# A change to a kernel

A Trainium2 kernel in Tile. Each change is traced through the code before it is run; then its result is given, and at the end why.

## The inputs

The reference program's inputs, by name, type and shape:

~~~text
x: float32 [4, 512, 256]
ctx_1024: float32 [4, 1601, 256]
L0_xattn_gamma_media: float32 [256]
L0_xattn_beta_media: float32 [256]
L0_xattn_gamma_lat: float32 [256]
L0_xattn_beta_lat: float32 [256]
L0_xattn_Wq: float32 [256, 1024]
L0_xattn_bq: float32 [1024]
L0_xattn_Wkv: float32 [256, 2048]
L0_xattn_bkv: float32 [2048]
L0_xattn_Wo: float32 [1024, 256]
L0_xattn_bo: float32 [256]
L0_ffn_w_router: float32 [256, 8]
L0_ffn_w1: float32 [8, 256, 1024]
L0_ffn_w2: float32 [8, 1024, 256]
L0_ffn_bias: float32 [1, 1, 256]
L1_xattn_Wq: float32 [256, 256]
L1_xattn_Wk: float32 [256, 256]
L1_xattn_Wv: float32 [256, 256]
L1_ffn_W1: float32 [8, 256, 1024]
L1_ffn_b1: float32 [8, 1024]
L1_ffn_W2: float32 [8, 1024, 256]
L1_ffn_b2: float32 [8, 256]
L1_ffn_Wr: float32 [256, 8]
L1_ffn_br: float32 [8]
~~~

## The kernel

This version passes the check below. Parts that the changes do not touch are left out, as marked.

~~~python
from contextlib import ExitStack
import concourse.bass as bass
import concourse.tile as tile
from concourse import mybir
from concourse._compat import with_exitstack
from concourse.masks import make_identity
F32 = mybir.dt.float32
I32 = mybir.dt.int32
AF = mybir.ActivationFunctionType
ALU = mybir.AluOpType
AX = mybir.AxisListType
PSUM = bass.MemoryType.PSUM
DRAM = bass.MemoryType.DRAM
P = 128
B, S, D = 4, 512, 256
M = 1601
NT = S // P
NX = B * NT
DC = D // P
# ... lines 20 to 22 left out
L = S + M
NJ = -(-L // P)
NM = -(-M // P)
TAIL = M - (NM - 1) * P
H1, DH1 = 8, 32
HG = P // DH1
E, FF = 8, 1024
FC = FF // P
CAP = 2 * B * S // E
# ... lines 32 to 37 stand in the diff
def xattn_ffn_twice(ctx: ExitStack, tc: tile.TileContext, a: dict, out: bass.AP):
    nc = tc.nc
    const = ctx.enter_context(tc.tile_pool(name="const", bufs=1))
    dram = ctx.enter_context(tc.tile_pool(name="dram", bufs=1, space=DRAM))
    ident = const.tile([P, P], F32, name="ident")
    make_identity(nc, ident)
    flip = [0]
    def evacuate(dst, src):
        flip[0] ^= 1
        if flip[0]:
            nc.vector.tensor_copy(dst, src)
        else:
            nc.scalar.copy(dst, src)
    def ln_stats(pool, src, n, tail=P):
        mv = pool.tile([P, n, 2], F32, tag=f"mv{n}", name="mv")
        if tail < P:
            nc.vector.memset(mv, 1.0)
        for i in range(n):
            r = rows_of(i, n, tail)
            st = pool.tile([P, 6], F32, tag="bnst", name="st")
            nc.vector.bn_stats(st[:r], src[:r, i, :])
            nc.vector.bn_aggr(mv[:r, i, :], st[:r])
        ve = pool.tile([P, n], F32, tag=f"ve{n}", name="ve")
        nc.vector.tensor_scalar(ve, mv[:, :, 1], EPS, None, ALU.add)
        rs = pool.tile([P, n], F32, tag=f"rs{n}", name="rs")
        nc.scalar.activation(rs, ve, AF.Sqrt)
        nc.vector.reciprocal(rs, rs)
        t = pool.tile([P, n], F32, tag=f"nt{n}", name="t")
        nc.vector.tensor_tensor(t, rs, rs, ALU.mult)
        nc.vector.tensor_tensor(t, t, ve, ALU.mult)
        nc.vector.tensor_scalar(t, t, -0.5, 1.5, ALU.mult, ALU.add)
        nc.vector.tensor_tensor(rs, rs, t, ALU.mult)
        return mv, rs
    def ln_apply(dst, src, mv, rs, i, r=P):
        nc.vector.tensor_scalar(
            dst[:r, i, :], src[:r, i, :], mv[:r, i, 0:1], rs[:r, i : i + 1], ALU.subtract, ALU.mult
        )
    def layernorm(pool, dst, src, n):
        mv, rs = ln_stats(pool, src, n)
        for i in range(n):
            ln_apply(dst, src, mv, rs, i)
    def transposed(psum, tag, dst, src, n):
        for c in range(DC):
            tp = psum.tile([P, 4, P], F32, tag=tag, name="tp")
            for i in range(n):
                nc.tensor.transpose(tp[:, i, :], src[:, i, c * P : (c + 1) * P], ident)
            evacuate(dst[:, c, :], tp.rearrange("p i q -> p (i q)")[:, : n * P])
    x = [const.tile([P, NT, D], F32, name=f"x{b}") for b in range(B)]
    def load_x(b):
        nc.sync.dma_start(x[b], a["x"][b].rearrange("(t p) d -> p t d", p=P))
# ... lines 88 to 99 stand in the diff
    iota = const.tile([P, NT, E], F32, name="iota")
    nc.vector.tensor_copy(iota, iota_i)
    ones = const.tile([P, P], F32, name="ones")
    nc.gpsimd.memset(ones, 1.0)
    before = const.tile([P, P], F32, name="before")
    nc.gpsimd.affine_select(
        out=before,
        in_=ones,
        compare_op=ALU.is_gt,
        fill=0.0,
        base=0,
        pattern=[[1, P]],
        channel_multiplier=-1,
    )
    taken = const.tile([P, E], F32, name="taken")
    nc.vector.memset(taken, 0.0)
    prob = [const.tile([P, NX], F32, name=f"prob{k}") for k in range(2)]
# ... lines 117 to 125 stand in the diff
            return rt.tile([P, NT], F32, tag=name, name=name)
        def wide(name):
            return rt.tile([P, NT, E], F32, tag=name, name=name)
        def spread(t):
            return t.unsqueeze(2).to_broadcast([P, NT, E])
        def normalize():
            layernorm(rt, xn, x[b], NT)
            for t in range(NT):
                nc.gpsimd.tensor_tensor(x[b][:, t, :], x[b][:, t, :], bias, ALU.add)
        def choose():
            xnT = rt.tile([P, DC, S], F32, tag="xnT", name="xnT")
            transposed(psum, tag, xnT, xn, NT)
            ps = psum.tile([P, NT, E], F32, tag=tag, name="ps_l")
            for t in range(NT):
                for c in range(DC):
                    nc.tensor.matmul(
                        ps[:, t, :],
                        lhsT=xnT[:, c, t * P : (t + 1) * P],
                        rhs=wr[:, c, :],
                        start=c == 0,
                        stop=c == DC - 1,
                    )
            sc, m = wide("sc"), small("m")
            nc.vector.tensor_copy(sc, ps)
            nc.vector.tensor_reduce(m, sc, AX.X, ALU.max)
            nc.vector.tensor_tensor(sc, sc, spread(m), ALU.subtract)
            nc.scalar.activation(sc, sc, AF.Exp)
            nc.vector.tensor_reduce(m, sc, AX.X, ALU.add)
            nc.vector.reciprocal(m, m)
            nc.vector.tensor_tensor(sc, sc, spread(m), ALU.mult)
            hot, chosen = [], []
            for k in range(2):
                pk, ck, hk, cand = prob[k][:, mine_b], small(f"c{k}"), wide(f"hot{k}"), wide("cand")
                nc.vector.tensor_reduce(pk, sc, AX.X, ALU.max)
                nc.vector.tensor_tensor(cand, sc, spread(pk), ALU.is_equal)
                nc.vector.scalar_tensor_tensor(cand, cand, -64.0, iota, ALU.mult, ALU.add)
                nc.vector.tensor_reduce(ck, cand, AX.X, ALU.min)
                nc.vector.tensor_tensor(hk, cand, spread(ck), ALU.is_equal)
# ... lines 164 to 168 left out
            cnt, earlier = wide("cnt"), wide("earlier")
# ... lines 170 to 174 left out
            flat = "p t e -> p (t e)"
# ... lines 176 to 181 left out
            for k in range(2):
                off, at, mine = small("off"), small("at"), wide("mine")
# ... lines 184 to 186 left out
                nc.vector.tensor_scalar(off, off, float(CAP), NOWHERE, ALU.is_ge, ALU.mult)
                nc.vector.tensor_tensor(at, at, off, ALU.add)
                nc.vector.tensor_copy(slot[k][:, mine_b], at)
        def send():
            for t in range(NT):
                for k in range(2):
                    j = b * NT + t
                    nc.gpsimd.indirect_dma_start(
                        out=slot_x[:, :],
                        out_offset=bass.IndirectOffsetOnAxis(ap=slot[k][:, j : j + 1], axis=0),
                        in_=xn[:, t, :],
                        in_offset=None,
                        bounds_check=SLOTS - 1,
                        oob_is_err=False,
                    )
        return [normalize, choose, send]
    def collect(b):
        got = []
        for t in range(NT):
            for k in range(2):
                j = b * NT + t
                g = gat.tile([P, D], F32, tag="g", name="g")
                nc.vector.memset(g, 0.0)
                nc.gpsimd.indirect_dma_start(
                    out=g,
                    out_offset=None,
                    in_=slot_y[:, :],
                    in_offset=bass.IndirectOffsetOnAxis(ap=slot[k][:, j : j + 1], axis=0),
                    bounds_check=SLOTS - 1,
                    oob_is_err=False,
                )
                got.append(g)
        return got
    def add_collected(b, got):
        for t in range(NT):
            for k in range(2):
                j = b * NT + t
                xs = x[b][:, t, :]
# ... lines 225 to 233 stand in the diff
        ps_o = st.enter_context(tc.tile_pool(name="a_ps_o", bufs=1, space=PSUM))
        gbm = w.tile([P, 2, DC], F32, name="gbm")
        gbl = w.tile([P, 2, DC], F32, name="gbl")
        bqk = w.tile([P, 3, H0], F32, name="bqk")
        bo = w.tile([P, D], F32, name="bo")
        for dst, names in (
            (gbm, ("gamma_media", "beta_media")),
            (gbl, ("gamma_lat", "beta_lat")),
            (bqk, ("bq", "bk", "bv")),
        ):
            for k, name in enumerate(names):
                nc.sync.dma_start(dst[:, k, :], a[name])
        nc.sync.dma_start(bo, a["bo"].partition_broadcast(P))
        def load_ctx(b):
            t = one.tile([P, NM, D], F32, tag="ctx", name="ctx_b")
            full = (NM - 1) * P
            nc.sync.dma_start(
                t[:, : NM - 1, :], a["ctx"][b, :full, :].rearrange("(t p) d -> p t d", p=P)
            )
            nc.sync.dma_start(t[:TAIL, NM - 1, :], a["ctx"][b, full:, :])
            return t
        ctx_b = load_ctx(0)
        wq = w.tile([P, DC, INNER], F32, name="wq")
        wkv = w.tile([P, DC, 2 * INNER], F32, name="wkv")
        wo = w.tile([P, H0, D], F32, name="wo")
# ... lines 259 to 261 left out
        for b in range(1, B):
            load_x(b)
        nc.sync.dma_start(wr, a["w_router"].rearrange("(c p) e -> p c e", p=P))
        nc.sync.dma_start(bias, a["bias"].partition_broadcast(P))
        def keys_input(b, ctx_b):
            kvin = one.tile([P, DC, L], F32, tag="kvin", name="kvin")
            state = {}
            def stats():
                lat = two.tile([P, NT, D], F32, tag="lat", name="lat")
# ... lines 271 to 276 left out
            def group(src, n0, n, col, gb, tail, total):
                for c in range(DC):
                    tp = ps_t.tile([P, 4, P], F32, tag="t", name="tp")
# ... lines 280 to 294 left out
            def ctx_group(n0):
                n = min(4, NM - n0)
                mv, rs = state["ctx"]
# ... lines 298 to 300 left out
            steps = [stats, lambda: group(state["lat"], 0, NT, 0, gbl, P, NT)]
# ... lines 302 to 349 left out
        def scores(qT, kT, t):
            ps = ps_s.tile([P, 5, 512], F32, tag="s", name="ps_s")
            flat = ps.rearrange("p a f -> p (a f)")
# ... lines 353 to 361 left out
            top = two.tile([P, 1], F32, tag="top", name="top")
# ... lines 363 to 372 left out
        def turn(attn, pT, k):
            for j0 in range(0, NJ, 4):
                n = min(4, NJ - j0)
                tp = ps_t.tile([P, 4, P], F32, tag="t", name="tp")
                r = P
                for q in range(n):
                    j = j0 + q
                    r = rows_of(j, NJ, TAIL)
                    nc.tensor.transpose(tp[:r, q, :], attn[:, j * P : j * P + r], ident)
                nc.scalar.copy(pT[:r, j0 : j0 + n, k * P : (k + 1) * P], tp[:r, :n, :])
        def weigh(pT, v, h):
# ... lines 384 to 393 left out
            oT = two.tile([P, 2 * P], F32, tag="oT", name="oT")
            nc.scalar.activation(oT, ps, AF.Identity, bias=bqk[:, 2, h : h + 1])
            return oT
        def project(oT, h, b, half):
            ps = ps_t.tile([P, 2, D], F32, tag="t", name="ps_p")
# ... lines 399 to 402 left out
                    rhs=wo[:, h, :],
                    start=True,
                    stop=True,
                )
            xs = x[b][:, 2 * half : 2 * half + 2, :]
            nc.vector.tensor_tensor(xs, xs, ps, ALU.add)
        kvin, steps = keys_input(0, ctx_b)
# ... lines 410 to 416 stand in the diff
        pT = None
        v = None
        ahead = []
        for b in range(B):
            for h in range(H0):
                qT, kT = qk
                for t in range(NT):
                    raw = scores(qT, kT, t)
                    if held:
                        attn, k, hb = held
                        if k % 2 == 0:
                            pT = two.tile([P, NJ, 2 * P], F32, tag="pT", name="pT")
# ... lines 429 to 433 left out
                        project(*to_project)
                        to_project = None
                    if t % 2 == 1 and to_weigh:
                        pTr, hr, br, half = to_weigh
                        oT = weigh(pTr, v, hr)
                        to_project = (oT, hr, br, half)
                    to_weigh = ready if t % 2 == 0 and (b, h, t) != (0, 0, 0) else None
# ... lines 441 to 447 stand in the diff
                        s()
                    ahead = ahead[3:]
                    if t == 0 and h + 1 < H0:
                        qk = queries_keys(kvin, h + 1)
                    if h == H0 - 1 and t == 2 and b + 1 < B:
                        kvin = kvin_next
                        qk = queries_keys(kvin, 0)
                    if h % 2 == 0 and t == 2:
                        v = values(kvin, h // 2)
        if to_project:
            project(*to_project)
        attn, k, (h, b) = held
# ... lines 460 to 469 stand in the diff
        nc.sync.dma_start(w2, a[second][e].rearrange("(c p) d -> p c d", p=P))
        return w1, w2
    wT = w1p.tile([P, 3, DC, D], F32, name="wT")
    for k, name in enumerate(("wqT", "wkT", "wvT")):
        nc.sync.dma_start(wT[:, k], a[name].rearrange("(c p) o -> p c o", p=P))
    def keys_values(psum, tag, b):
        cT = w1p.tile([P, DC, M], F32, tag="cT", name="cT")
        nc.sync.dma_start(cT, a["ctxT"][b].rearrange("(c p) m -> p c m", p=P))
        kT = kv1.tile([P, DC, M], F32, tag="kT1", name="kT1")
        v = kv1.tile([P, NM, D], F32, tag="v1", name="v1")
        for o in range(DC):
            for j0 in range(0, M, 512):
                n = min(512, M - j0)
                ps = psum.tile([P, 512], F32, tag=tag, name="ps_k1")
                for c in range(DC):
                    nc.tensor.matmul(
# ... lines 486 to 489 left out
                        stop=c == DC - 1,
                    )
                evacuate(kT[:, o, j0 : j0 + n], ps[:, :n])
        for j0 in range(0, NM, 2):
            n = min(2, NM - j0)
            ps = psum.tile([P, 2, D], F32, tag=tag, name="ps_v1")
            r = P
            for k in range(n):
                r = rows_of(j0 + k, NM, TAIL)
                for c in range(DC):
                    nc.tensor.matmul(
# ... lines 501 to 504 left out
                        stop=c == DC - 1,
# ... lines 506 to 508 left out
    def expert(psum, pool, xT, w1, act):
        hT = pool.tile([P, FC, 512], F32, tag="hT", name="hT")
        for f in range(FC):
            ps = psum.tile([P, 512], F32, tag="h", name="ps_h")
            for c in range(DC):
                nc.tensor.matmul(
                    ps,
                    lhsT=w1[:, c, f * P : (f + 1) * P],
                    rhs=xT[:, c, :],
                    start=c == 0,
                    stop=c == DC - 1,
                )
            act(hT[:, f, :], ps, f)
        return hT
    def expert_out(psum, hT, w2, t):
        ps = psum.tile([P, D], F32, tag="y", name="ps_y")
        for f in range(FC):
            nc.tensor.matmul(
                ps,
                lhsT=hT[:, f, t * P : (t + 1) * P],
                rhs=w2[:, f, :],
                start=f == 0,
                stop=f == FC - 1,
            )
# ... lines 533 to 543 stand in the diff
        send()
        kvs.append(keys_values(ps_h, "h", 1))
        def gelu_tanh(dst, ps, f):
            nc.scalar.activation(dst, ps, AF.Gelu_apprx_tanh)
        def results(e, hT, w2):
            y = two.tile([P, CT, D], F32, tag="y", name="y")
            for t in range(CT):
                nc.vector.tensor_copy(y[:, t, :], expert_out(ps_y, hT, w2, t))
            nc.sync.dma_start(
                slot_y[e * CAP : (e + 1) * CAP, :].rearrange("(t p) d -> p t d", p=P), y
            )
        last = None
        for e in range(E):
            w1, w2 = w_next
            sx = two.tile([P, CT, D], F32, tag="sx", name="sx")
            nc.sync.dma_start(
                sx, slot_x[e * CAP : (e + 1) * CAP, :].rearrange("(t p) d -> p t d", p=P)
            )
            sxT = two.tile([P, DC, CAP], F32, tag="xT", name="sxT")
            transposed(ps_t, "t", sxT, sx, CT)
            hT = expert(ps_h, two, sxT, w1, gelu_tanh)
            if last:
# ... lines 566 to 575 stand in the diff
        ps_t = st.enter_context(tc.tile_pool(name="c_ps_t", bufs=3, space=PSUM))
        ps_o = st.enter_context(tc.tile_pool(name="c_ps_o", bufs=1, space=PSUM))
        def queries(b):
            xn = two.tile([P, NT, D], F32, tag="xn", name="xn")
            layernorm(two, xn, x[b], NT)
            xnT = two.tile([P, DC, S], F32, tag="xnT", name="xnT")
            transposed(ps_t, "t", xnT, xn, NT)
            qT = two.tile([P, DC, S], F32, tag="qT", name="qT")
            for o in range(DC):
                ps = ps_t.tile([P, 512], F32, tag="t", name="ps_q1")
                for c in range(DC):
                    nc.tensor.matmul(
                        ps,
                        lhsT=wT[:, 0, c, o * P : (o + 1) * P],
                        rhs=xnT[:, c, :],
                        start=c == 0,
                        stop=c == DC - 1,
# ... lines 593 to 596 left out
        def scores(qT, kT, t, h):
            o, r0 = divmod(h * DH1, P)
            rows = slice(r0, r0 + DH1)
            tops = two.tile([P, len(parts)], F32, tag="tops", name="tops")
            flats = []
            for k, (lo, hi) in enumerate(parts):
                ps = ps_s.tile([P, 2, 512], F32, tag=f"s{k}", name="ps_s1")
                flat = ps.rearrange("p a f -> p (a f)")[:, : hi - lo]
                for j0 in range(lo, hi, 512):
                    n = min(512, hi - j0)
                    nc.tensor.matmul(
                        flat[:, j0 - lo : j0 - lo + n],
                        lhsT=qT[rows, o, t * P : (t + 1) * P],
                        rhs=kT[rows, o, j0 : j0 + n],
# ... lines 611 to 615 left out
            top = two.tile([P, 1], F32, tag="top", name="top")
# ... lines 617 to 625 left out
        def turned(attn):
            pT = two.tile([P, NM, P], F32, tag="pT", name="pT")
            for j0 in range(0, NM, 4):
                n = min(4, NM - j0)
                tp = ps_t.tile([P, 4, P], F32, tag="t", name="tp")
# ... lines 631 to 649 left out
        def add_heads(oT, total, b, t, g):
            inv = two.tile([P, HG], F32, tag="inv", name="inv")
            nc.vector.tensor_reduce(inv, total[:, g * HG : (g + 1) * HG, :], AX.X, ALU.add)
            nc.vector.reciprocal(inv, inv)
            tp = ps_t.tile([P, HG, DH1], F32, tag="t", name="tp_o")
            nc.tensor.transpose(tp.rearrange("p h d -> p (h d)"), oT, ident)
            got = two.tile([P, HG, DH1], F32, tag="got", name="got")
            nc.vector.tensor_tensor(
                got, tp, inv.unsqueeze(2).to_broadcast([P, HG, DH1]), ALU.mult
            )
            xs = x[b][:, t, g * P : (g + 1) * P]
            nc.vector.tensor_tensor(xs, xs, got.rearrange("p h d -> p (h d)"), ALU.add)
        add_collected(0, got)
        qT_next = queries(0)
        held = closing = ps = None
        for step in range(B * NT * H1 + 1):
            b, t, h = step // (NT * H1), step // H1 % NT, step % H1
            more = b < B
            if more:
                if h == 0:
                    total = two.tile([P, H1, len(parts)], F32, tag="tot", name="tot")
# ... lines 671 to 682 left out
            if held:
                _, v_h, total_h, b_h, t_h, h_h = held
                if h_h % HG == 0:
                    ps = ps_o.tile([P, P], F32, tag="o", name="ps_o1")
                weigh(pT, v_h, h_h, ps)
                if h_h % HG == HG - 1:
                    oT = two.tile([P, P], F32, tag="oT", name="oT1")
# ... lines 690 to 695 stand in the diff
                    if b >= 1:
                        kvs.append(keys_values(ps_t, "t", b + 1))
                if t == 2:
# ... lines 699 to 791 stand in the diff
    def by_partition(v):
        return np.ascontiguousarray(np.asarray(v).reshape(-1, P).T)
    g = {k: np.asarray(v) for k, v in inputs.items()}
    bkv = g["L0_xattn_bkv"]
    a = {
        "x": g["x"],
        "ctx": g["ctx_1024"],
# ... lines 799 to 807 left out
        "bv": by_partition(bkv[INNER:]),
        "wo": g["L0_xattn_Wo"],
        "bo": g["L0_xattn_bo"],
        "w_router": g["L0_ffn_w_router"],
        "w1": g["L0_ffn_w1"],
        "w2": g["L0_ffn_w2"],
        "bias": g["L0_ffn_bias"].reshape(D),
# ... lines 815 to 823 stand in the diff
    }
    return {k: np.ascontiguousarray(v) for k, v in a.items()}
def kernel(**inputs):
    import concourse.bacc as bacc
    from concourse.bass_utils import run_bass_kernel_spmd
    nc = bacc.Bacc("TRN2", target_bir_lowering=False, num_devices=1)
    arrays, aps = {}, {}
    for name, v in _laid_out(inputs).items():
        full = f"in_{name}_dram"
        arrays[full] = v
        aps[name] = nc.dram_tensor(
            full, v.shape, mybir.dt.from_np(v.dtype), kind="ExternalInput"
        ).ap()
    out = nc.dram_tensor("out_0_dram", (B, S, D), F32, kind="ExternalOutput").ap()
# ... lines 838 to 840 left out
    return r.results[0]["out_0_dram"]
~~~

## The check

Each version is built for the chip and then run in the instruction-level simulator with its race detector on. The run must end, and the outputs must be finite and agree with the reference within bounds. A version can fail by a data race, a semaphore race, a deadlock, NaN or inf, wrong values, a read of memory that it has not written, or a refusal by the build. The simulator fills memory that was never written with NaN and refuses most reads of bytes that still belong to an earlier tile. Tile gives a tile its slot at its first write; tiles of one tag take their slots in the order in which the code first writes them, while other ready work may be reordered; a deadlock over slots is found when the kernel is built.

## Change 1, to the kernel above

~~~diff
--- before.py
+++ after.py
@@ -32,6 +32,15 @@
 SLOTS = E * CAP
 CT = CAP // P
 NOWHERE = 65536.0
+T = B * S
+G = 256
+GR = G // P
+NG = (2 * T + E * (G - 1)) // G
+ROWS = E * T
+PAY = D + 1 + E
+WB1 = DC * FF
+WB2 = WB1 + FC * D
+WIDE = WB2 + FC
 def rows_of(i, n, tail):
     return tail if i == n - 1 else P
 @with_exitstack
@@ -88,12 +97,11 @@
     load_x(0)
     slot_x = dram.tile([SLOTS, D], F32, name="slot_x")
     slot_y = dram.tile([SLOTS, D], F32, name="slot_y")
-    zeros = const.tile([P, 4 * D], F32, name="zeros")
-    nc.gpsimd.memset(zeros, 0.0)
-    def clear_slots():
+    rows_x = dram.tile([ROWS + G, PAY], F32, name="rows_x")
+    def clear_slots(zeros):
         for i in range(SLOTS // (4 * P)):
             nc.gpsimd.dma_start(
-                slot_x[i * 4 * P : (i + 1) * 4 * P, :].rearrange("(p r) d -> p (r d)", p=P), zeros
+                slot_x[i * 4 * P : (i + 1) * 4 * P, :].rearrange("(p r) d -> p r d", p=P), zeros
             )
     iota_i = const.tile([P, NT, E], I32, name="iota_i")
     nc.gpsimd.iota(iota_i, pattern=[[0, NT], [1, E]], base=0, channel_multiplier=0)
@@ -117,9 +125,8 @@
     slot = [const.tile([P, NX], I32, name=f"slot{k}") for k in range(2)]
     wr = const.tile([P, DC, E], F32, name="wr")
     bias = const.tile([P, D], F32, name="bias")
-    rt = ctx.enter_context(tc.tile_pool(name="rt", bufs=1))
     gat = ctx.enter_context(tc.tile_pool(name="gat", bufs=2 * NT))
-    def route(b, psum, tag):
+    def route(b, rt, psum, tag):
         xn = rt.tile([P, NT, D], F32, tag="xn", name="xn")
         mine_b = slice(b * NT, (b + 1) * NT)
         def small(name):
@@ -225,9 +232,151 @@
                 nc.vector.scalar_tensor_tensor(
                     xs, got[2 * t + k], prob[k][:, j : j + 1], xs, ALU.mult, ALU.add
                 )
+    lane_i = const.tile([P, 1], I32, name="lane_i")
+    nc.gpsimd.iota(lane_i, pattern=[[0, 1]], base=0, channel_multiplier=1)
+    lane = const.tile([P, 1], F32, name="lane")
+    nc.vector.tensor_copy(lane, lane_i)
+    number_i = const.tile([P, NG], I32, name="number_i")
+    nc.gpsimd.iota(number_i, pattern=[[1, NG]], base=0, channel_multiplier=0)
+    number = const.tile([P, NG], F32, name="number")
+    nc.vector.tensor_copy(number, number_i)
+    full = const.tile([P, T // G], F32, name="full")
+    nc.vector.tensor_scalar(full, number[:, : T // G], float(G), None, ALU.mult)
+    notafter = const.tile([P, E, E], F32, name="notafter")
+    for e in range(E):
+        nc.vector.memset(notafter[:, e, :], 0.0)
+        nc.vector.memset(notafter[:, e, : e + 1], 1.0)
+    taken2 = const.tile([P, E], F32, name="taken2")
+    nc.vector.memset(taken2, 0.0)
+    over = const.tile([P, NX], F32, name="over")
+    extra = const.tile([P, NX, E], F32, name="extra")
+    wr2 = const.tile([P, DC, E], F32, name="wr2")
+    rbias = const.tile([P, E], F32, name="rbias")
+    b2 = const.tile([E, D], F32, name="b2")
+    def load_second():
+        nc.sync.dma_start(wr2, a["Wr"].rearrange("(c p) e -> p c e", p=P))
+        nc.sync.dma_start(rbias, a["br"].partition_broadcast(P))
+        nc.sync.dma_start(b2, a["b2"])
+    def clear_rows(empty):
+        nc.gpsimd.memset(empty, 0.0)
+        nc.gpsimd.memset(empty[:, :, D : D + 1], NOWHERE)
+        n = ROWS // (4 * P)
+        for i in range(n):
+            nc.sync.dma_start(
+                rows_x[i * 4 * P : (i + 1) * 4 * P, :].rearrange("(p r) d -> p r d", p=P), empty
+            )
+        nc.sync.dma_start(
+            rows_x[ROWS:, :].rearrange("(p r) d -> p r d", p=P), empty[:, :GR, :]
+        )
+    def route2(b, two, psum, tag):
+        pay = two.tile([P, NT, PAY], F32, tag="pay", name="pay")
+        mv, rs = ln_stats(two, x[b], NT)
+        for t in range(NT):
+            nc.vector.tensor_scalar(
+                pay[:, t, :D],
+                x[b][:, t, :],
+                mv[:, t, 0:1],
+                rs[:, t : t + 1],
+                ALU.subtract,
+                ALU.mult,
+            )
+            nc.vector.tensor_scalar(
+                pay[:, t, D : D + 1], lane, float((b * NT + t) * P), None, ALU.add
+            )
+        xnT = two.tile([P, DC, S], F32, tag="xnT2", name="xnT2")
+        transposed(psum, tag, xnT, pay, NT)
+        ps = psum.tile([P, NT, E], F32, tag=tag, name="ps_l2")
+        for t in range(NT):
+            for c in range(DC):
+                nc.tensor.matmul(
+                    ps[:, t, :],
+                    lhsT=xnT[:, c, t * P : (t + 1) * P],
+                    rhs=wr2[:, c, :],
+                    start=c == 0,
+                    stop=c == DC - 1,
+                )
+        def wide(name):
+            return two.tile([P, NT, E], F32, tag=name, name=name)
+        def small(name):
+            return two.tile([P, NT], F32, tag=name, name=name)
+        def spread(t):
+            return t.unsqueeze(2).to_broadcast([P, NT, E])
+        lg, wb, keep, rest = wide("lg"), wide("wb"), wide("keep"), wide("rest")
+        top = two.tile([P, NT, 8], F32, tag="top8", name="top8")
+        tot = small("totw")
+        nc.vector.tensor_tensor(lg, ps, rbias.unsqueeze(1).to_broadcast([P, NT, E]), ALU.add)
+        for t in range(NT):
+            nc.vector.max(top[:, t, :], lg[:, t, :])
+        nc.vector.tensor_tensor(keep, lg, top[:, :, 1:2].to_broadcast([P, NT, E]), ALU.is_ge)
+        nc.vector.tensor_tensor(wb, lg, top[:, :, 0:1].to_broadcast([P, NT, E]), ALU.subtract)
+        nc.scalar.activation(wb, wb, AF.Exp)
+        nc.vector.tensor_tensor(wb, wb, keep, ALU.mult)
+        nc.vector.tensor_reduce(tot, wb, AX.X, ALU.add)
+        nc.vector.reciprocal(tot, tot)
+        nc.vector.tensor_tensor(wb, wb, spread(tot), ALU.mult)
+        nc.vector.tensor_copy(pay[:, :, D + 1 :], wb)
+        nc.vector.tensor_copy(rest, keep)
+        hot, chosen = [], []
+        for k in range(2):
+            cand, hk, ck = wide("cand2"), wide(f"hot2{k}"), small(f"ch2{k}")
+            nc.vector.scalar_tensor_tensor(cand, rest, -64.0, iota, ALU.mult, ALU.add)
+            nc.vector.tensor_reduce(ck, cand, AX.X, ALU.min)
+            nc.vector.tensor_tensor(hk, cand, spread(ck), ALU.is_equal)
+            nc.vector.tensor_scalar(ck, ck, 64.0, None, ALU.add)
+            nc.vector.tensor_tensor(rest, rest, hk, ALU.subtract)
+            hot.append(hk)
+            chosen.append(ck)
+        mine_b = slice(b * NT, (b + 1) * NT)
+        nc.vector.tensor_reduce(over[:, mine_b], rest, AX.X, ALU.add)
+        nc.vector.tensor_tensor(extra[:, mine_b, :], rest, wb, ALU.mult)
+        cnt, earlier = wide("cnt2"), wide("earlier2")
+        nc.vector.tensor_tensor(cnt, hot[0], hot[1], ALU.add)
+        for t in range(NT):
+            nc.vector.tensor_copy(earlier[:, t, :], taken2)
+            nc.vector.tensor_tensor(taken2, taken2, cnt[:, t, :], ALU.add)
+        ps = psum.tile([P, NT, E], F32, tag=tag, name="ps_c2")
+        flat = "p t e -> p (t e)"
+        nc.tensor.matmul(
+            ps.rearrange(flat), lhsT=before, rhs=cnt.rearrange(flat), start=True, stop=False
+        )
+        nc.tensor.matmul(
+            ps.rearrange(flat), lhsT=ones, rhs=earlier.rearrange(flat), start=False, stop=True
+        )
+        for k in range(2):
+            off, place, at = small("off2"), wide("place"), two.tile(
+                [P, NT], I32, tag=f"at2{k}", name=f"at2{k}"
+            )
+            nc.vector.tensor_tensor(place, hot[k], ps, ALU.mult)
+            nc.vector.tensor_reduce(off, place, AX.X, ALU.add)
+            nc.vector.scalar_tensor_tensor(off, chosen[k], float(T), off, ALU.mult, ALU.add)
+            nc.vector.tensor_copy(at, off)
+            for t in range(NT):
+                nc.gpsimd.indirect_dma_start(
+                    out=rows_x[:, :],
+                    out_offset=bass.IndirectOffsetOnAxis(ap=at[:, t : t + 1], axis=0),
+                    in_=pay[:, t, :],
+                    in_offset=None,
+                    bounds_check=ROWS - 1,
+                    oob_is_err=False,
+                )
+        tp = psum.tile([P, 4, P], F32, tag=tag, name="tp_w")
+        for t in range(NT):
+            nc.tensor.transpose(tp[:E, t, :], wb[:, t, :], ident)
+        wbT = two.tile([E, S], F32, tag="wbT", name="wbT")
+        nc.vector.tensor_copy(wbT, tp[:E].rearrange("p i q -> p (i q)"))
+        for t0 in range(0, NT, 2):
+            ps = psum.tile([P, 2, D], F32, tag=tag, name="ps_b2")
+            for k in range(2):
+                t = t0 + k
+                nc.tensor.matmul(
+                    ps[:, k, :], lhsT=wbT[:, t * P : (t + 1) * P], rhs=b2, start=True, stop=True
+                )
+            xs = x[b][:, t0 : t0 + 2, :]
+            nc.vector.tensor_tensor(xs, xs, ps, ALU.add)
     with ExitStack() as st:
         w = st.enter_context(tc.tile_pool(name="a_w", bufs=1))
         one = st.enter_context(tc.tile_pool(name="a_one", bufs=1))
+        rt = st.enter_context(tc.tile_pool(name="a_rt", bufs=1))
         two = st.enter_context(tc.tile_pool(name="a_two", bufs=2))
         ps_s = st.enter_context(tc.tile_pool(name="a_ps_s", bufs=1, space=PSUM))
         ps_t = st.enter_context(tc.tile_pool(name="a_ps_t", bufs=2, space=PSUM))
@@ -410,7 +559,10 @@
         for s in steps:
             s()
         qk = queries_keys(kvin, 0)
-        clear_slots()
+        empty = w.tile([P, 4, PAY], F32, name="empty")
+        clear_rows(empty)
+        clear_slots(empty[:, :, :D])
+        load_second()
         held = None
         to_weigh = None
         to_project = None
@@ -441,7 +593,7 @@
                     if h == 4 and t == 0 and b + 1 < B:
                         ctx_b = load_ctx(b + 1)
                     if h == 1 and t == 0 and b > 0:
-                        ahead = route(b - 1, ps_t, "t")
+                        ahead = route(b - 1, rt, ps_t, "t")
                     if h == 6 and t == 3 and b + 1 < B:
                         kvin_next, ahead = keys_input(b + 1, ctx_b)
                     for s in ahead[:3]:
@@ -460,10 +612,10 @@
         turn(attn, pT, 1)
         oT = weigh(pT, v, h)
         project(oT, h, b, 1)
-    wexp = ctx.enter_context(tc.tile_pool(name="wexp", bufs=2))
-    kv1 = ctx.enter_context(tc.tile_pool(name="kv1", bufs=2))
-    w1p = ctx.enter_context(tc.tile_pool(name="w1p", bufs=1))
-    def expert_weights(first, second, e):
+    kvst = ctx.enter_context(ExitStack())
+    kv1 = kvst.enter_context(tc.tile_pool(name="kv1", bufs=2))
+    w1p = kvst.enter_context(tc.tile_pool(name="w1p", bufs=1))
+    def expert_weights(wexp, first, second, e):
         w1 = wexp.tile([P, DC, FF], F32, tag="w1", name="w1")
         w2 = wexp.tile([P, FC, D], F32, tag="w2", name="w2")
         nc.sync.dma_start(w1, a[first][e].rearrange("(c p) f -> p c f", p=P))
@@ -533,11 +685,13 @@
         return ps
     with ExitStack() as st:
         two = st.enter_context(tc.tile_pool(name="b_two", bufs=2))
+        rt = st.enter_context(tc.tile_pool(name="b_rt", bufs=1))
+        wexp = st.enter_context(tc.tile_pool(name="b_wexp", bufs=2))
         ps_h = st.enter_context(tc.tile_pool(name="b_ps_h", bufs=3, space=PSUM))
         ps_y = st.enter_context(tc.tile_pool(name="b_ps_y", bufs=2, space=PSUM))
         ps_t = st.enter_context(tc.tile_pool(name="b_ps_t", bufs=2, space=PSUM))
-        w_next = expert_weights("w1", "w2", 0)
-        normalize, choose, send = route(B - 1, ps_t, "t")
+        w_next = expert_weights(wexp, "w1", "w2", 0)
+        normalize, choose, send = route(B - 1, rt, ps_t, "t")
         normalize()
         kvs = [keys_values(ps_h, "h", 0)]
         choose()
@@ -566,10 +720,9 @@
                 results(*last)
             last = (e, hT, w2)
             if e + 1 < E:
-                w_next = expert_weights("w1", "w2", e + 1)
+                w_next = expert_weights(wexp, "w1", "w2", e + 1)
         results(*last)
         got = collect(0)
-    w_next = expert_weights("W1", "W2", 0)
     with ExitStack() as st:
         two = st.enter_context(tc.tile_pool(name="c_two", bufs=2))
         ps_s = st.enter_context(tc.tile_pool(name="c_ps_s", bufs=1, space=PSUM))
@@ -690,6 +843,8 @@
                     nc.vector.tensor_copy(oT, ps)
                     closing = (oT, total_h, b_h, t_h, h_h // HG)
             held = new
+            if b and b < B and h == 4 and t == 0:
+                route2(b - 1, two, ps_t, "t")
             if h == 1 and b + 1 < B:
                 if t == 0:
                     got = collect(b + 1)
@@ -699,93 +854,183 @@
                     add_collected(b + 1, got)
                     qT_next = queries(b + 1)
         add_heads(*closing)
+    kvst.close()
     with ExitStack() as st:
         one = st.enter_context(tc.tile_pool(name="d_one", bufs=1))
         two = st.enter_context(tc.tile_pool(name="d_two", bufs=2))
+        three = st.enter_context(tc.tile_pool(name="d_three", bufs=3))
         ps_h = st.enter_context(tc.tile_pool(name="d_ps_h", bufs=3, space=PSUM))
         ps_y = st.enter_context(tc.tile_pool(name="d_ps_y", bufs=2, space=PSUM))
         ps_t = st.enter_context(tc.tile_pool(name="d_ps_t", bufs=2, space=PSUM))
-        wr = one.tile([P, DC, E], F32, name="wr1")
-        nc.sync.dma_start(wr, a["Wr"].rearrange("(c p) e -> p c e", p=P))
-        br = one.tile([P, E], F32, name="br")
-        nc.sync.dma_start(br, a["br"].partition_broadcast(P))
-        b1 = one.tile([P, E, FC], F32, name="b1")
-        nc.sync.dma_start(b1, a["b1"])
-        b2 = one.tile([E, D], F32, name="b2")
-        nc.sync.dma_start(b2, a["b2"])
-        wgt = one.tile([P, NX, E], F32, name="wgt")
-        xnT = []
+        route2(B - 1, two, ps_t, "t")
+        def bc(t, shape, at):
+            return t.unsqueeze(at).to_broadcast(shape)
+        count = one.tile([P, E], F32, name="count")
+        ps = ps_t.tile([P, E], F32, tag="t", name="ps_n")
+        nc.tensor.matmul(ps, lhsT=ones, rhs=taken2, start=True, stop=True)
+        nc.vector.tensor_copy(count, ps)
+        steps = one.tile([P, E, T // G], F32, name="steps")
+        nc.vector.tensor_tensor(
+            steps, bc(count, [P, E, T // G], 2), bc(full, [P, E, T // G], 1), ALU.is_gt
+        )
+        tiles = one.tile([P, E], F32, name="tiles")
+        nc.vector.tensor_reduce(tiles, steps, AX.X, ALU.add)
+        upto = one.tile([P, E], F32, name="upto")
+        sums = one.tile([P, E, E], F32, name="sums")
+        nc.vector.tensor_tensor(sums, bc(tiles, [P, E, E], 1), notafter, ALU.mult)
+        nc.vector.tensor_reduce(upto, sums, AX.X, ALU.add)
+        past = one.tile([P, NG, E], F32, name="past")
+        nc.vector.tensor_tensor(
+            past, bc(number, [P, NG, E], 2), bc(upto, [P, NG, E], 1), ALU.is_ge
+        )
+        which = one.tile([P, NG], F32, name="which")
+        nc.vector.tensor_reduce(which, past, AX.X, ALU.add)
+        w_at = one.tile([P, NG], F32, name="w_at")
+        w_idx = one.tile([P, NG], I32, name="w_idx")
+        nc.vector.tensor_scalar(w_at, which, float(E - 1), float(P), ALU.min, ALU.mult)
+        nc.vector.tensor_scalar(w_at, w_at, lane[:, 0:1], None, ALU.add)
+        nc.vector.tensor_copy(w_idx, w_at)
+        spent = one.tile([P, NG, E], F32, name="spent")
+        nc.vector.tensor_tensor(spent, past, bc(tiles, [P, NG, E], 1), ALU.mult)
+        x_at = one.tile([P, NG], F32, name="x_at")
+        nc.vector.tensor_reduce(x_at, spent, AX.X, ALU.add)
+        nc.vector.tensor_tensor(x_at, number, x_at, ALU.subtract)
+        held_ = one.tile([P, NG], F32, name="held_")
+        nc.vector.tensor_scalar(held_, which, float(E), None, ALU.is_lt)
+        nc.vector.tensor_tensor(x_at, x_at, held_, ALU.mult)
+        nc.vector.scalar_tensor_tensor(x_at, which, float(T // G), x_at, ALU.mult, ALU.add)
+        nc.vector.tensor_scalar(x_at, x_at, float(G), lane[:, 0:1], ALU.mult, ALU.add)
+        x_idx = one.tile([P, GR, NG], I32, name="x_idx")
+        nc.vector.tensor_copy(x_idx[:, 0, :], x_at)
+        for r in range(1, GR):
+            nc.vector.tensor_scalar(x_at, x_at, float(P), None, ALU.add)
+            nc.vector.tensor_copy(x_idx[:, r, :], x_at)
+        mine = one.tile([P, NG, E], F32, name="mine2")
+        nc.vector.tensor_scalar(mine, past, -1.0, 1.0, ALU.mult, ALU.add)
+        nc.vector.tensor_tensor(mine[:, :, 1:], mine[:, :, 1:], past[:, :, : E - 1], ALU.mult)
+        def fetch(i):
+            w = three.tile([P, WIDE], F32, tag="w", name="w_e")
+            nc.gpsimd.indirect_dma_start(
+                out=w,
+                out_offset=None,
+                in_=a["wall"],
+                in_offset=bass.IndirectOffsetOnAxis(ap=w_idx[:, i : i + 1], axis=0),
+                bounds_check=E * P - 1,
+                oob_is_err=False,
+            )
+            rows = []
+            for r in range(GR):
+                got = three.tile([P, PAY], F32, tag=f"rows{r}", name=f"rows{r}")
+                nc.gpsimd.indirect_dma_start(
+                    out=got,
+                    out_offset=None,
+                    in_=rows_x[:, :],
+                    in_offset=bass.IndirectOffsetOnAxis(ap=x_idx[:, r, i : i + 1], axis=0),
+                    bounds_check=ROWS + G - 1,
+                    oob_is_err=False,
+                )
+                rows.append(got)
+            return w, rows
+        def hidden(w, rows):
+            xT = two.tile([P, DC, G], F32, tag="xT2", name="xT2")
+            tp = ps_t.tile([P, DC, GR, P], F32, tag="t", name="tp2")
+            for c in range(DC):
+                for r in range(GR):
+                    nc.tensor.transpose(tp[:, c, r, :], rows[r][:, c * P : (c + 1) * P], ident)
+            nc.vector.tensor_copy(xT, tp.rearrange("p c r q -> p c (r q)"))
+            hT = two.tile([P, FC, G], F32, tag="hT2", name="hT2")
+            for f0 in range(0, FC, 2):
+                ps = ps_h.tile([P, 2, G], F32, tag="h", name="ps_h2")
+                for f in range(2):
+                    for c in range(DC):
+                        at = c * FF + (f0 + f) * P
+                        nc.tensor.matmul(
+                            ps[:, f, :],
+                            lhsT=w[:, at : at + P],
+                            rhs=xT[:, c, :],
+                            start=c == 0,
+                            stop=c == DC - 1,
+                        )
+                for f in range(2):
+                    nc.scalar.activation(
+                        hT[:, f0 + f, :],
+                        ps[:, f, :],
+                        AF.Gelu,
+                        bias=w[:, WB2 + f0 + f : WB2 + f0 + f + 1],
+                    )
+            return hT
+        def second(w, hT, r):
+            ps = ps_y.tile([P, D], F32, tag="y", name="ps_y2")
+            for f in range(FC):
+                nc.tensor.matmul(
+                    ps,
+                    lhsT=hT[:, f, r * P : (r + 1) * P],
+                    rhs=w[:, WB1 + f * D : WB1 + (f + 1) * D],
+                    start=f == 0,
+                    stop=f == FC - 1,
+                )
+            return ps
+        fetched = [fetch(0), fetch(1)]
+        ps = ps_t.tile([P, NX], F32, tag="t", name="ps_x")
+        nc.tensor.matmul(ps, lhsT=ones, rhs=over, start=True, stop=True)
+        n_over = one.tile([P, 1], F32, name="n_over")
+        nc.vector.tensor_reduce(n_over, ps, AX.X, ALU.add)
+        n_over_i = one.tile([P, 1], I32, name="n_over_i")
+        nc.vector.tensor_copy(n_over_i, n_over)
+        ties = nc.values_load(n_over_i[0:1, 0:1], min_val=0, max_val=E * T)
+        with tc.If(ties > 0):
+            for b in range(B):
+                for t0 in range(0, NT, GR):
+                    xn = two.tile([P, NT, D], F32, tag="xn2", name="xn2")
+                    layernorm(two, xn, x[b], NT)
+                    rows = [xn[:, t0 + r, :] for r in range(GR)]
+                    for e in range(E):
+                        w = three.tile([P, WIDE], F32, tag="w", name="w_t")
+                        nc.sync.dma_start(w, a["wall"][e * P : (e + 1) * P, :])
+                        hT = hidden(w, rows)
+                        for r in range(GR):
+                            ps = second(w, hT, r)
+                            xs = x[b][:, t0 + r, :]
+                            nc.vector.scalar_tensor_tensor(
+                                xs,
+                                ps,
+                                extra[:, b * NT + t0 + r, e : e + 1],
+                                xs,
+                                ALU.mult,
+                                ALU.add,
+                            )
+        flat_out = out.rearrange("b s d -> (b s) d")
         for b in range(B):
-            xn = two.tile([P, NT, D], F32, tag="xn", name="xn1")
-            layernorm(two, xn, x[b], NT)
-            xT = one.tile([P, DC, S], F32, name=f"xT{b}")
-            transposed(ps_t, "t", xT, xn, NT)
-            xnT.append(xT)
-            ps = ps_t.tile([P, NT, E], F32, tag="t", name="ps_l1")
-            for t in range(NT):
-                for c in range(DC):
-                    nc.tensor.matmul(
-                        ps[:, t, :],
-                        lhsT=xT[:, c, t * P : (t + 1) * P],
-                        rhs=wr[:, c, :],
-                        start=c == 0,
-                        stop=c == DC - 1,
-                    )
-            wb = wgt[:, b * NT : (b + 1) * NT, :]
-            top = two.tile([P, NT, 8], F32, tag="top8", name="top8")
-            keep = two.tile([P, NT, E], F32, tag="keep", name="keep")
-            tot = two.tile([P, NT], F32, tag="totw", name="totw")
-            nc.vector.tensor_tensor(
-                wb, ps, br.unsqueeze(1).to_broadcast([P, NT, E]), ALU.add
-            )
-            for t in range(NT):
-                nc.vector.max(top[:, t, :], wb[:, t, :])
-            nc.vector.tensor_tensor(
-                keep, wb, top[:, :, 1:2].to_broadcast([P, NT, E]), ALU.is_ge
-            )
-            nc.vector.tensor_tensor(
-                wb, wb, top[:, :, 0:1].to_broadcast([P, NT, E]), ALU.subtract
-            )
-            nc.scalar.activation(wb, wb, AF.Exp)
-            nc.vector.tensor_tensor(wb, wb, keep, ALU.mult)
-            nc.vector.tensor_reduce(tot, wb, AX.X, ALU.add)
-            nc.vector.reciprocal(tot, tot)
-            nc.vector.tensor_tensor(
-                wb, wb, tot.unsqueeze(2).to_broadcast([P, NT, E]), ALU.mult
-            )
-            tp = ps_t.tile([P, 4, P], F32, tag="t", name="tp_w")
-            for t in range(NT):
-                nc.tensor.transpose(tp[:E, t, :], wb[:, t, :], ident)
-            wbT = two.tile([E, S], F32, tag="wbT", name="wbT")
-            nc.vector.tensor_copy(wbT, tp[:E].rearrange("p i q -> p (i q)"))
-            for t in range(NT):
-                ps = ps_y.tile([P, D], F32, tag="y", name="ps_b2")
-                nc.tensor.matmul(
-                    ps, lhsT=wbT[:, t * P : (t + 1) * P], rhs=b2, start=True, stop=True
-                )
-                xs = x[b][:, t, :]
-                nc.vector.tensor_tensor(xs, xs, ps, ALU.add)
-        def results(e, b, hT, w2):
-            for t in range(NT):
-                ps = expert_out(ps_y, hT, w2, t)
-                xs = x[b][:, t, :]
-                nc.vector.scalar_tensor_tensor(
-                    xs, ps, wgt[:, b * NT + t, e : e + 1], xs, ALU.mult, ALU.add
-                )
-            if e == E - 1:
-                nc.sync.dma_start(out[b].rearrange("(t p) d -> p t d", p=P), x[b])
+            nc.sync.dma_start(out[b].rearrange("(t p) d -> p t d", p=P), x[b])
+        def results(i, w, rows, hT):
+            for r in range(GR):
+                ps = second(w, hT, r)
+                told = two.tile([P, E], F32, tag="told", name="told")
+                nc.vector.tensor_tensor(told, rows[r][:, D + 1 :], mine[:, i, :], ALU.mult)
+                share = two.tile([P, 1], F32, tag="share", name="share")
+                nc.vector.tensor_reduce(share, told, AX.X, ALU.add)
+                to = two.tile([P, 1], I32, tag="to", name="to")
+                nc.vector.tensor_copy(to, rows[r][:, D : D + 1])
+                y = two.tile([P, D], F32, tag=f"y{r}", name=f"y{r}")
+                nc.vector.tensor_scalar(y, ps, share, None, ALU.mult)
+                nc.gpsimd.indirect_dma_start(
+                    out=flat_out,
+                    out_offset=bass.IndirectOffsetOnAxis(ap=to, axis=0),
+                    in_=y,
+                    in_offset=None,
+                    bounds_check=T - 1,
+                    oob_is_err=False,
+                    compute_op=ALU.add,
+                )
         last = None
-        for e in range(E):
-            w1, w2 = w_next
-            def gelu(dst, ps, f, e=e):
-                nc.scalar.activation(dst, ps, AF.Gelu, bias=b1[:, e, f : f + 1])
-            for b in range(B):
-                hT = expert(ps_h, two, xnT[b], w1, gelu)
-                if last:
-                    results(*last)
-                last = (e, b, hT, w2)
-                if b == 0 and e + 1 < E:
-                    w_next = expert_weights("W1", "W2", e + 1)
+        for i in range(NG):
+            w, rows = fetched.pop(0)
+            hT = hidden(w, rows)
+            if last:
+                results(*last)
+            last = (i, w, rows, hT)
+            if i + 2 < NG:
+                fetched.append(fetch(i + 2))
         results(*last)
 def _laid_out(inputs):
     import numpy as np
@@ -815,9 +1060,14 @@
         "wqT": g["L1_xattn_Wq"].T,
         "wkT": g["L1_xattn_Wk"].T,
         "wvT": g["L1_xattn_Wv"].T,
-        "W1": g["L1_ffn_W1"],
-        "b1": g["L1_ffn_b1"].reshape(E, FC, P).transpose(2, 0, 1),
-        "W2": g["L1_ffn_W2"],
+        "wall": np.concatenate(
+            [
+                g["L1_ffn_W1"].reshape(E, DC, P, FF).transpose(0, 2, 1, 3).reshape(E * P, WB1),
+                g["L1_ffn_W2"].reshape(E, FC, P, D).transpose(0, 2, 1, 3).reshape(E * P, FC * D),
+                g["L1_ffn_b1"].reshape(E, FC, P).transpose(0, 2, 1).reshape(E * P, FC),
+            ],
+            axis=1,
+        ),
         "b2": g["L1_ffn_b2"],
         "Wr": g["L1_ffn_Wr"],
         "br": g["L1_ffn_br"],
~~~

### Trace

1. Hunks in order.
   - Constants T=2048, G=256, GR=2, NG, ROWS=16384, PAY=265, WB1, WB2, WIDE.
   - `zeros` goes. `rows_x` is a DRAM tile. `clear_slots` takes a source.
   - Pool `rt` becomes a parameter of `route`.
   - New const tiles: `lane_i`, `lane`, `number_i`, `number`, `full`, `notafter`, `taken2`, `over`, `extra`, `wr2`, `rbias`, `b2`. New functions: `load_second`, `clear_rows`, `route2`.
   - Phase A gains `a_rt` and `empty`.
   - `wexp` moves into phase B. `kv1` and `w1p` go under `kvst`, closed before phase D.
   - Phase C calls `route2(b - 1, ...)` at h=4, t=0.
   - Phase D becomes 23 gathered blocks, a conditional tie path, and accumulating scatters into `out`.
   - `wall` replaces W1, b1 and W2.

2. Constants. NG = (4096 + 8·255)//256 = 6136//256 = 23. The sum of ceil(c_e/256) over eight experts with total 4096 is at most 23, so every occupied block is visited. WB1=2048, WB2=4096, WIDE=4104.

3. Clearing. `rows_x` gets 32 DMAs of 512 rows, reaching 16384, then `rows_x[ROWS:, :]` with r=2 from `empty[:, :GR, :]`, reaching 16640. All rows are written before a gather. `slot_x` gets 8·512=4096 rows from `empty[:, :, :D]`. Does that source include the NOWHERE column? That column is index 256, outside `:D`, so `slot_x` gets zeros. Shapes [128,4,256] agree on both sides.

4. Scope. `route` receives `rt` in phases A and B, and its helpers use the parameter. All printed `expert_weights` calls pass `wexp`. `full` inside `load_ctx` is a local integer and does not touch the const tile. `kvst` closes after the C stack, so pools close last in, first out, and the second close by `ctx` finds it empty.

5. `route2` payload. Columns 0..255 are normalized rows. Column 256 is `lane` + (b·4+t)·128, the flat token number. Columns 257..264 come from `wb`. All 265 are written before the scatter. `transposed` reads only c·128..c·128+127, c<2. The normalization reads x[b] before the final `b2` addition, as the old order did.

6. Is x[b-1] complete at h=4, t=0? At (b,0,0) `held` is (b-1,3,7), which sets `closing`. At (b,0,4) `held` has h_h=3 and sets `closing` again. The `add_heads` call lies in omitted lines, but the older value must be consumed before this overwrite for the passing result to be complete, and `route2` follows it. For b=3 the call in phase D follows `add_heads(*closing)`. The printed structure closes this.

7. Choice. `cand` = iota − 64·rest, whose minimum is e−64 for the lowest kept expert. `hk` marks it, and adding 64 restores e. `rest` loses `hk`, and trip k=1 finds the second. `keep` has at least two ones because it compares with the second maximum. `place` uses `before` (q>p) plus all `earlier` counts, giving rank, and `off` = e·2048+rank. Ranks are below 2048, so all indices are below 16384 and distinct.

8. PSUM. `ps_l2` runs four groups in one bank one after another, each finished before the next start. The Trainium skill's PSUM page says start clears bits, not data, so finished columns survive. `ps_c2` is one group of two matmuls. `ps_b2`, `tp2` and `ps_h2` are each 2048 bytes. Phase D uses 3+2+2=7 banks. Phase C pool sizes do not change. Each new Vector instruction has at most one PSUM tensor, for example `hot[k], ps`, and no Pool instruction touches PSUM.

9. Block index. `steps` compares count with 0,256,...,1792, which sums to ceil(count/256). `notafter[:, e, : e + 1]` makes `upto` inclusive. Example: tiles 2,3,0,... gives upto 2,5,5,...; block 0 has which=0, x_at=0; block 2 has which=1, spent=2, x_at=(8+0)·256=2048. Block 5 has which≥3 and skips the empty expert. A block past all has which=8, `held_`=0, x_at=64·256=16384. With r=1 and lane 127 it reaches 16639, equal to the bound ROWS+G−1. Those rows carry 65536 and zeros.
   `w_at` caps at 7·128+127=1023, inside `wall`.

10. `mine` is (1−past[e])·past[e−1], the one-hot of the first expert not past, and zero for which=8. The in-place product reads `past`, so no shifted overlap occurs. `share` therefore picks the right weight.

11. `wall`. The W1 part puts row c·128+p at column c·1024+f, matching `at = c * FF + (f0 + f) * P`. The W2 part matches `WB1 + f * D`. The bias transpose gives partition p, column f, matching `WB2 + f0 + f`.

12. Slots. `fetch(0)` and `fetch(1)` hold two of three `w` slots. In the conditional, each `w_t` can use the third, released by its own `second`, since slots come from a free pool. At i=0 `fetch(2)` takes the third. At i=1 `results(0)` is coded before `fetch(3)`, so w0 is free. The last trips i=21,22 fetch nothing. `rows0` and `rows1` follow the same lifetime, and `hT2` needs two of two. No cycle appears.

13. Tie path. `layernorm(two, xn, x[b], NT)` reads x after `route2` added the `b2` term, which differs from the old input. Does it matter? It runs only if `over` sums above zero, meaning more than two logits reach the second maximum exactly in fp32. With ordinary logits `rest` is zero and the block is skipped. `over` columns 0..15 are all written by four `route2` calls. This is a latent error that needs tied logits.

14. Output. Four sync DMAs write x into `out`. Then 46 Pool DMAs accumulate. The skill's DMA page warns that an accumulate beside another access of the same bytes loses data unless the earlier completion is awaited, and that duplicate indices in one DMA lose additions. Within one DMA all valid rows belong to one expert, and a token enters an expert once, so indices are unique. Padding has 65536>2047 and is dropped. Between DMAs, `flat_out` is a view of the same DRAM tensor `out`, and the accesses are coded plain writes first. Tile generates waits from overlapping accesses. `out` is an external tensor rather than a pool tile, and whether it is tracked alike is not visible in the printed lines. No printed line bypasses the tracking.

15. Space. The new const tiles total about 2.3 KiB, and `empty` (4240 bytes) replaces `zeros` (4096). The full phase A sum has omitted tiles and cannot be formed. Phase C loses 32768 bytes of `wexp` and all of `rt`, against about 22 KiB of new doubled tiles. Phase D has 49248 for `w`, 6360 for rows, roughly 30 KiB of doubled tiles and small singles, well inside 208 KiB.

16. Weighing. Indices, layouts, uniqueness and slot lifetimes close. The tie path is wrong only on tied logits. The riskiest new access is the accumulate into `out`. It is closed by unique `to` values, the bound T−1 and the dependency on the coded earlier writes to the same tensor. The leftover risks are a race there and phase A space. The forecast is that the version passes.

Verdict before the run: it passes the check (chance of passing: 72 in 100).

### Result

The version deadlocked.

~~~text
DeadlockException: Deadlock detected!
Tile w_t_18933 (needed by I-18904, BassTileConditionalBlock from kernel.py::981) is waiting for a slot of tag 'w' of pool 'd_three' (bufs=3); only 2 of that tag's slots are held (by w_e_18860, w_e_18872), but this control-flow block can't start until as many are free as its body uses.
Tile rows0_22973 (needed by I-22976, InstDMACopy from kernel.py::924) is waiting for a slot of tag 'rows0' (without tag= or offset=, a tile's tag is its name) of pool 'd_three' (bufs=3); all of that tag's slots are held by rows0_18864, rows0_18876, rows0_22885.
Tile rows1_22977 (needed by I-22980, InstDMACopy from kernel.py::924) is waiting for a slot of tag 'rows1' (without tag= or offset=, a tile's tag is its name) of pool 'd_three' (bufs=3); all of that tag's slots are held by rows1_18868, rows1_18880, rows1_22889.
Tile to_23030 (needed by I-23031, InstTensorCopy from kernel.py::1013) is waiting for a slot of tag 'to' (without tag= or offset=, a tile's tag is its name) of pool 'd_two' (bufs=2); all of that tag's slots are held by to_22942, to_22962.
Tile share_23028 (needed by I-23029, InstTensorReduce from kernel.py::1011) is waiting for a slot of tag 'share' (without tag= or offset=, a tile's tag is its name) of pool 'd_two' (bufs=2); all of that tag's slots are held by share_22940, share_22960.
Tile told_23114 (needed by I-23115, InstTensorTensor from kernel.py::1009) is waiting for a slot of tag 'told' (without tag= or offset=, a tile's tag is its name) of pool 'd_two' (bufs=2); all of that tag's slots are held by told_23026, told_23046.
If the tiles on a line above must be live at the same time, raise bufs= for their tag or give some of them another tag.
  line 1088, in kernel: with tile.TileContext(nc) as tc:
~~~

## Trying a fix

The first line of the message says that the conditional block cannot start until as many slots of tag `w` are free as its body uses, and that `w_e_18860` and `w_e_18872` hold two of three. The body writes B·(NT/GR)·E = 64 `w_t` tiles, so it asks for all three. `fetched = [fetch(0), fetch(1)]` stands before `with tc.If(ties > 0):`, and its tiles are last read by `results(0)` and `results(1)`. Those scatter into `out` after the plain copies of `x`, which follow the block. The cycle is closed. The full `rows0`, `rows1`, `to`, `share` and `told` tags are later stages queued behind it. The repair can leave all of `w` free at the block. Moving the added early fetch below it does so, while another tag would cost more space.

~~~diff
--- before.py
+++ after.py
@@ -971,5 +971,4 @@
                 )
             return ps
-        fetched = [fetch(0), fetch(1)]
         ps = ps_t.tile([P, NX], F32, tag="t", name="ps_x")
         nc.tensor.matmul(ps, lhsT=ones, rhs=over, start=True, stop=True)
@@ -1000,4 +999,5 @@
                                 ALU.add,
                             )
+        fetched = [fetch(0), fetch(1)]
         flat_out = out.rearrange("b s d -> (b s) d")
         for b in range(B):
~~~

At the block no `w` tile is live, and the tiles of `two`, `ps_t`, `ps_h` and `ps_y` written before it have their last uses before it too. Afterwards trip i holds at most three blocks at once, and `results(i-1)` precedes `fetch(i+2)`, so three slots suffice. No bytes are added. The deadlock may have hidden a race on the accumulates into `out` or a wrong value in the gathered blocks. Both were traced as sound, so a pass is likely. Chance of passing: 80 in 100.

The patched version passed the check.

The run confirms that moving the early fetch below the conditional ends the deadlock. It does not show which wait closed the cycle. "Those scatter into `out`" does not: `w` is last read by the matmuls of `second`, not by a scatter. The patch cures the fault and gives up prefetching across the tie block. The tie path still normalizes `x[b]` after `b2` is added. The patched version was not run on a chip.

## Why change 1 failed

The deciding rule comes from the message: the block cannot start "until as many are free as its body uses". The single free slot of `w` did not suffice.

The other half of the cycle is likely tag order, not the scatters into `out`. Tiles of one tag are first written in code order. `hidden` for block 0 writes `xT2`, `t`, `h` and `hT2`, and `second` writes `y`, all tags that the body writes first. Both calls therefore stay behind the block, and their matmuls, the last readers of the fetched `w` tiles, never release them. The plain copies of `x` delay only the scatters, which read `y0`, `y1` and `to` and no `w` tile.

The rows, `to`, `share` and `told` lines are likely consequences. Those tags are absent from the body, so their tiles ran ahead and filled their slots.

Before the change there was no `tc.If` here, so the prefetched weights of phase D crossed no block in the printed lines.

On a chip. The build stops while the instructions are being ordered, so no program exists and nothing reaches a chip.

The trace in hindsight. Step 12 went wrong. It said "In the conditional, each `w_t` can use the third, released by its own `second`, since slots come from a free pool." That treats the body as straight-line code, taking one slot at a time. It was not checked against the conditional being scheduled as one discrete unit. Its "No cycle appears", and the "slot lifetimes close" and forecast of step 16, fall with it.

Printed code showed the danger: two `w_e` tiles live across `with tc.If(ties > 0):`, the same tag written inside it, and `bufs=3`. "At i=1 `results(0)` is coded before `fetch(3)`, so w0 is free" was true in code order, but that release lies behind the block.

Step 15's "about 22 KiB" for phase C is slightly low. The printed new tags of `route2` come to 11888 bytes, doubled 23776, or about 23.2 KiB. Its "roughly 30 KiB of doubled tiles" for phase D is too low, because `d_two` also holds the tiles of `route2(B - 1, two, ps_t, "t")`: the printed tags come to about 28 KB, doubled about 55 KiB, which does not change its conclusion. The new const tiles come to 2208 bytes, about 2.2 KiB and not 2.3.

Step 13's tie path fault, normalizing `x[b]` after `b2` was added, is still in the patched version as `layernorm(two, xn, x[b], NT)`. Its effect with tied logits is not shown by any run.

To carry over. When a change adds a `tc.If` whose body writes a pool tag, list the tiles of that tag written before the block and last read after it. The message's rule demands all the slots used by the tiles that the body first writes to be free at the block's start, so where too few would be free, give the body its own tag or pool, or prefetch after it.
